# A change to a kernel

A Trainium2 kernel in raw Bass. Each change is traced through the code before it is run; then its result is given, and at the end why.

## The inputs

From the reference program:

~~~python
kernel_name = 'mk_xattn_ffn_d4_seqx_r8_913e8e'
~~~

The reference program's inputs, by name, type and shape:

~~~text
x: float32 [8, 256, 128]
ctx_1024: float32 [8, 64, 128]
L0_xattn_Wq: float32 [128, 128]
L0_xattn_Wkv: float32 [128, 16]
L0_xattn_Wo: float32 [128, 128]
L0_ffn_norm_g: float32 [128]
L0_ffn_norm_b: float32 [128]
L0_ffn_slot_g: float32 [128]
L0_ffn_slot_b: float32 [128]
L0_ffn_scale: float32 [1]
L0_ffn_slot_embeds: float32 [16, 64, 128]
L0_ffn_Wg: float32 [16, 128, 256]
L0_ffn_bg: float32 [16, 256]
L0_ffn_Wu: float32 [16, 128, 256]
L0_ffn_bu: float32 [16, 256]
L0_ffn_Wd: float32 [16, 256, 128]
L0_ffn_bd: float32 [16, 128]
L1_xattn_w_sim: float32 [384]
L1_xattn_b_sim: float32 [1]
L1_xattn_W_qv: float32 [512, 128]
L1_xattn_b_qv: float32 [128]
L1_ffn_gate_w: float32 [64, 128]
L1_ffn_gate_bias: float32 [64]
L1_ffn_Wg: float32 [64, 88, 128]
L1_ffn_Wu: float32 [64, 88, 128]
L1_ffn_Wd: float32 [64, 128, 88]
L1_ffn_Sg: float32 [176, 128]
L1_ffn_Su: float32 [176, 128]
L1_ffn_Sd: float32 [128, 176]
L2_xattn_Wq_w: float32 [128, 128]
L2_xattn_Wq_b: float32 [128]
L2_xattn_Wk_w: float32 [128, 128]
L2_xattn_Wk_b: float32 [128]
L2_xattn_Wv_w: float32 [128, 128]
L2_xattn_Wv_b: float32 [128]
L2_ffn_router_w: float32 [8, 128]
L2_ffn_w1: float32 [128, 1536]
L2_ffn_w2: float32 [1536, 128]
L3_xattn_Wk: float32 [128, 128]
L3_xattn_Wv: float32 [128, 128]
L3_xattn_bv: float32 [128]
L3_xattn_Wq: float32 [128, 128]
L3_xattn_bq: float32 [128]
L3_xattn_Wo: float32 [128, 128]
L3_xattn_bo: float32 [128]
L3_ffn_w1: float32 [512, 128]
L3_ffn_conv_w: float32 [512, 1, 3]
L3_ffn_conv_b: float32 [512]
L3_ffn_w2: float32 [128, 512]
~~~

## The kernel

This version passes the check below. Parts that the changes do not touch are left out, as marked.

~~~python
from contextlib import ExitStack
import concourse.bass as bass
from concourse import mybir
ALU = mybir.AluOpType
ACT = mybir.ActivationFunctionType
AX = mybir.AxisListType
F32 = mybir.dt.float32
BF16 = mybir.dt.bfloat16
F32R = mybir.dt.float32r
P = 128
B, N, D = 8, 256, 128
C = 64
T = B * N
NT = T // P
TB = N // P
# ... lines 16 to 40 left out
def build_program(nc, A, out):
    with ExitStack() as ctx:
        def sb(name, shape, dt=F32):
            return ctx.enter_context(nc.sbuf_tensor(name, shape, dt))
        def sem(name):
            return ctx.enter_context(nc.semaphore(name))
        psum = ctx.enter_context(nc.psum_tensor("psum", [P, 8, 512], F32))
        X = sb("X", [P, NT, D])
# ... lines 49 to 51 left out
        ident = sb("ident", [P, P])
# ... lines 53 to 56 left out
        scal = sb("scal", [P, 2])
        stats = sb("stats", [P, NT, 6])
        mv = sb("mv", [P, NT, 2])
        veps = sb("veps", [P, NT])
        rstd = sb("rstd", [P, NT])
# ... lines 62 to 68 stand in the diff
        wv0 = sb("wv0", [P, HD])
        wo0 = sb("wo0", [P, D])
        headmask = sb("headmask", [P, H0])
        seT = sb("seT", [P, ES])
        w1f = seT[:, 0:HID3]
# ... lines 74 to 96 left out
        xpad = xw[:, 0:2 * B * (N + 2)].rearrange("p (h t) -> p h t", h=2)
# ... lines 98 to 103 left out
        def carve(*shape, dt=F32):
            n = 1
            for k in shape:
                n *= k
            words = n if dt == F32 else (n + 1) // 2
            v = arena[:, taken[0]:taken[0] + words]
            taken[0] += words
            assert taken[0] <= ARENA, taken[0]
            if dt != F32:
                v = v.bitcast(dt)
            if len(shape) == 2:
                v = v.rearrange("p (a b) -> p a b", a=shape[0])
            elif len(shape) == 3:
                v = v.rearrange("p (a b c) -> p a b c", a=shape[0], b=shape[1])
            elif len(shape) == 4:
                v = v.rearrange("p (a b c d) -> p a b c d", a=shape[0], b=shape[1], c=shape[2])
            return v
        def bank(k):
            return psum[:, k, :]
# ... lines 123 to 143 left out
        taken[0] = eo_from
        eo = carve(NC0, B, D + 1)
        nmA = carve(NT)
        rinvA = carve(NT)
# ... lines 148 to 155 stand in the diff
        recB = carve(4, 2)
        taken[0] = at_experts
        eoT = carve(B, 2, S0)
        gel = carve(2, 512)
# ... lines 160 to 163 left out
        simT = carve(B // 2, N)
# ... lines 165 to 171 left out
        aT = carve(B // 2, N)
# ... lines 173 to 175 left out
        bt = carve(N)
        btn = carve(N)
# ... lines 178 to 297 left out
        et_sb = sem("et_sb")
        av_ready = sem("av_ready")
        y_ready = sem("y_ready")
        yT_ready = sem("yT_ready")
# ... lines 302 to 315 stand in the diff
        slots_mm = sem("slots_mm")
        slots_sb = sem("slots_sb")
        eg_ready = sem("eg_ready")
        eu_ready = sem("eu_ready")
# ... lines 320 to 365 left out
        down_done = sem("down_done")
        o1_done = sem("o1_done")
        ffn_tp = sem("ffn_tp")
        qk2_mm = sem("qk2_mm")
# ... lines 370 to 376 stand in the diff
        c3_mm = sem("c3_mm")
        c3_sb = sem("c3_sb")
        o2_sb = sem("o2_sb")
        wsum_done = sem("wsum_done")
# ... lines 381 to 400 left out
        def wide(ap, *shape):
            return ap.broadcast_to([P, *shape])
# ... lines 403 to 415 left out
        def logit_part(b, c0, n):
            return PT[:, c0:c0 + n, N * b:N * b + N]
# ... lines 418 to 423 left out
        def w2part(c, part):
            return w2all[:, c, P * part:P * part + P]
# ... lines 426 to 429 left out
        def padded(half, g):
            return xpad[:, half, :].rearrange("p (b n) -> p b n", b=B)[:, 2 * g:2 * g + 2, 1:N + 1]
# ... lines 432 to 434 left out
        def _(sp):
            xt = A["x"].rearrange("(t p) d -> p t d", p=P)
            for g in range(NG):
                sp.dma_start(X[:, 4 * g:4 * g + 4, :], xt[:, 4 * g:4 * g + 4, :]).then_inc(x_in[g], 16)
# ... lines 439 to 490 left out
            for g in range(NG):
                sp.wait_ge(x_done, 7 * NT + 4 * g + 4)
                sp.dma_start(ot[:, 4 * g:4 * g + 4, :], X[:, 4 * g:4 * g + 4, :]).then_inc(out_done, 16)
            sp.wait_ge(out_done, 16 * NG)
        @block.gpsimd
        def _(pool):
            step = [0]
            def then(ins):
                step[0] += 1
                ins.then_inc(pool_step, 1)
# ... lines 501 to 507 stand in the diff
                                    pattern=[[-1, P]], channel_multiplier=1))
            pool.memset(headmask[:, :], 1.0)
            then(pool.memset(ltmask[:, :, :], 1.0))
            then(pool.affine_select(out=headmask[:, :], in_=headmask[:, :], compare_op=ALU.is_ge, fill=0.0, base=0,
# ... lines 512 to 519 left out
            pool.tensor_copy(identb[:, :], ident[:, :]).then_inc(consts, 1)
            def ln_power(L, g):
                s = slice(4 * g, 4 * g + 4)
                pool.wait_ge(ln_var, NG * L + g + 1)
                if L != 1:
                    pool.tensor_tensor(rstd[:, s], veps[:, s], neghalf[:, s], ALU.pow).then_inc(ln_rstd, 1)
                    if applied_behind(L, g):
# ... lines 527 to 529 left out
                        then(pool.tensor_tensor(xn[:, s, :], X[:, s, :], wide(mv[:, s, 0:1], 4, D), ALU.subtract))
                        pool.tensor_tensor(xn[:, s, :], xn[:, s, :], wide(rstd[:, s].unsqueeze(2), 4, D), ALU.mult).then_inc(ln_xn, 1)
# ... lines 532 to 535 left out
                then(pool.tensor_tensor(rstd[:, s], rstd[:, s], epst[:, s], ALU.add))
# ... lines 537 to 601 left out
            def quantised_norm():
                def scaled(g):
                    s = slice(4 * g, 4 * g + 4)
                    pool.wait_ge(qi_done, 2 * g + 1)
                    pool.tensor_tensor(qa[:, s, :], xn[:, s, :], wide(qs3[:, s].unsqueeze(2), 4, D), ALU.mult).then_inc(ln_rstd, 1)
                for g in range(NG):
# ... lines 608 to 610 left out
                    then(pool.tensor_tensor(xn[:, s, :], X[:, s, :], wide(mv[:, s, 0:1], 4, D), ALU.subtract))
                    if g == 1:
                        scaled(0)
                    pool.tensor_tensor(xn[:, s, :], xn[:, s, :], wide(rstd[:, s].unsqueeze(2), 4, D), ALU.mult).then_inc(ln_xn, 1)
# ... lines 615 to 617 left out
            for L in range(LAYERS):
                if L == 7:
# ... lines 620 to 622 left out
                    pool.memset(edges[:, :, :, N + 1:N + 2].bitcast(F32), 0.0)
# ... lines 624 to 628 left out
                if L == 0:
                    pool.wait_ge(krep_done, 1)
                    for b in range(1, B, 2):
                        pool.tensor_tensor(kbd[:, b], wide(krep[:, b * C:(b + 1) * C].unsqueeze(1), H0, C),
                                           wide(headmask[:, :].unsqueeze(2), H0, C), ALU.mult).then_inc(kbd_done[1], 1)
                    pool.wait_ge(se_var, 1)
                    pool.tensor_tensor(srstd[:, 1, :], srstd[:, 0, :], neghalf[:, 0:ES // P], ALU.pow).then_inc(se_rstd, 1)
                if L == 1:
                    def shifted(n):
                        b, j = n // 4, n % 4
                        pool.wait_ge(row_sb, b + 1)
                        part = logit_part(b, 2 * j, 2)
                        pool.tensor_tensor(part, part, wide(row[:, :].unsqueeze(1), 2, N), ALU.subtract).then_inc(pt_shifted, 1)
                    for k in range(4 * B):
                        pool.wait_ge(brec_done, k + 1)
                        pool.tensor_tensor(qb[:, k % 4], qb[:, k % 4], wide(recB[:, k % 4].unsqueeze(2), 2, N), ALU.mult)\
# ... lines 645 to 652 left out
                if L == 2:
                    pool.wait_ge(ln_xn, NG * L + NG)
                    pool.tensor_tensor(X[:, :, :], X[:, :, :], wide(rows[:, ROW["qv1_b"], :].unsqueeze(1), NT, D), ALU.add)\
# ... lines 656 to 665 left out
                if L == 4:
# ... lines 667 to 669 left out
                    for part in range(3):
                        last = pool.affine_select(out=per_expert, in_=per_expert, compare_op=ALU.not_equal, fill=1.0, base=-E2 * part,
                                                  pattern=[[-1, E2], [0, P // 4]], channel_multiplier=1)
                        if part < 2:
# ... lines 674 to 678 left out
                if L == 6:
                    pool.wait_ge(ln_xn, NG * L + NG)
                    pool.tensor_tensor(X[:, :, :], X[:, :, :], wide(rows[:, ROW["o3_b"], :].unsqueeze(1), NT, D), ALU.add)\
# ... lines 682 to 686 left out
        def _(act):
            def copy(dst, src):
                return act.activation(dst, src, ACT.Copy)
            def load_table(func):
                act.activation(unused[:, :], epst[:, 0:1], func)
            def ln_evac_group(L, g):
                act.wait_ge(ln_tp, NG * L + g + 1)
                dst = xnT[:, 512 * g:512 * g + 512]
                if L == 1:
                    ins = act.activation(dst, bank(6 + g % 2), ACT.Identity, scale=cols[:, COL["norm_g"]:COL["norm_g"] + 1],
                                         bias=cols[:, COL["norm_b"]:COL["norm_b"] + 1])
                else:
                    ins = copy(dst, bank(6 + g % 2))
# ... lines 700 to 704 left out
            copy(krep, bank(0)).then_inc(krep_done, 1)
            act.wait_ge(consts, 1)
            vps = psum[:, 1, 0:B * HD].rearrange("p (b d) -> p b d", b=B)
            copy(vaug[0:C, :, 0, 0:HD], vps[0:C])
            copy(vaug[C:P, :, 1, 0:HD], vps[C:P]).then_inc(vaug_done, 1)
            ln_evac(0)
            for g in range(NG):
                act.wait_ge(q_mm, g + 1)
                act.activation(qT[:, 512 * g:512 * g + 512], bank(2 + g), ACT.Copy, scale=float(HD) ** -0.5).then_inc(q_sb, 1)
            for t in range(NT + 3):
                if t >= 3:
# ... lines 716 to 719 left out
                    copy(y0T[:, u % 2, :], psum[:, 7, 256:384]).then_inc(yT_sb, 1)
                if 1 <= t <= NT:
# ... lines 722 to 725 left out
                    copy(simET[:, u % 2, :], psum[:, 4:6, :].rearrange("p a n -> p (a n)")).then_inc(et_sb, 1)
                if t < NT:
# ... lines 728 to 730 left out
                    act.activation(simE[:, t % 2, :], simS[:, t % 2].rearrange("p h k -> p (h k)"), ACT.Exp).then_inc(exp_done, 1)
                if t == NT:
                    act.wait_ge(se_n, 2)
                    for g in range(2):
                        act.wait_ge(se_tp, g + 1)
                        act.activation(seT[:, 512 * g:512 * g + 512], bank(g), ACT.Identity, scale=slot_gs[:, 0:1], bias=slot_gs[:, 1:2])\
                            .then_inc(se_T, 1)
# ... lines 738 to 771 stand in the diff
                if q >= 8 and q % 4 == 0:
                    combine_exp(q // 4 - 2, 1)
                if q % 4 == 3 and q < 4 * B:
                    row_evac(q // 4)
# ... lines 776 to 779 left out
            def gate_up0_high(n, i, k, f):
# ... lines 781 to 783 left out
                copy(wgu_pair(f, 0), egu_part(k, f)).then_inc(wgu_hi, 1)
# ... lines 785 to 796 left out
            def eo_low(c):
                act.wait_ge(eoT_tp[0], c + 1)
                copy(eo[:, bass.ds(c, 1), 0:4, 0:D].rearrange("p a b o -> p (a b) o"), bank(6).rearrange("p (b o) -> p b o", o=D)).then_inc(eo_tok[0], 1)
# ... lines 800 to 824 left out
            load_table(ACT.Exp)
# ... lines 826 to 829 left out
            for q in range(B // 2):
# ... lines 831 to 833 left out
                for r in range(2):
                    own = slice(C * r, C * r + C)
                    last = act.activation(simT[own, q, :], psum[own, q, N * r:N * r + N], ACT.Identity, bias=dw2T[own, q:q + 1])
                last.then_inc(simT_sb, 1)
            for hf in range(2):
                act.wait_ge(sim_sub, hf + 1)
                act.activation(e1[:, 8 * hf:8 * hf + 8, :], s1[:, 8 * hf:8 * hf + 8, :], ACT.Exp).then_inc(sim_exp, 1)
            act.wait_ge(bt_max, 1)
            act.activation(bt[0:B, :], psum[0:B, 7, 0:N], ACT.Exp, bias=bsm[0:B, 0:1], accum_out=bsm[0:B, 1:2]).then_inc(bt_exp, 1)
            for hf in range(2):
                act.wait_ge(aT_tp, hf + 1)
                copy(aT[:, 2 * hf:2 * hf + 2, :], bank(2 + hf).rearrange("p (q n) -> p q n", q=2)).then_inc(aT_sb, 1)
            act.wait_ge(bt_tp, 2)
            copy(btT.rearrange("p (b w) -> p b w", b=B)[:, :, 0:2 * B:B],
                 psum[:, 7, 256:256 + TB * B].rearrange("p (k b) -> p b k", k=TB)).then_inc(btT_sb, 1)
            for g in range(NG):
                if g == 2:
                    act.wait_ge(hc_mm, 1)
                    copy(hc[0:B, :], psum[0:B, 7, 288:288 + D]).then_inc(hc_sb, 1)
                    act.wait_ge(hc_mm, 2)
                    copy(hcT, psum[:, 7, 416:416 + B]).then_inc(hc_sb, 1)
                act.wait_ge(hq_mm, g + 1)
                copy(hq_part(hqT, g), bank(HQ_BANKS[g]).rearrange("p (q n) -> p q n", q=2)).then_inc(hq_sb, 1)
            load_table(ACT.Sigmoid)
            for g in range(NG):
                r = slice(512 * g, 512 * g + 512)
                act.wait_ge(ln_tp, NG * 3 + g + 1)
                copy(xnT[:, r], bank(LN_BANKS[3][g])).then_inc(ln_xnT, 1)
                copy(norm_half(g, 0), bank(LN_BANKS[3][g])).then_inc(xh_hi, 1)
# ... lines 863 to 866 left out
            def gate_up1_high(c, slot, loaded):
# ... lines 868 to 870 left out
                copy(wgu[:, slot, 0, :], w1gu(slot)).then_inc(wgu_hi, 1)
            def down1_high(c, slot, loaded):
# ... lines 873 to 875 left out
                copy(wdn[:, slot, 0, :], w1dn(slot)).then_inc(wdn_hi, 1)
# ... lines 877 to 881 left out
            def hidden1_high(n, s):
# ... lines 883 to 885 left out
                copy(hh[:, s % 4, 0, :], h1[:, s % 2, :]).then_inc(hh_hi, 1)
# ... lines 887 to 889 left out
            copy(selr[:, :, :], sel1)
            for m in range(2 * NG):
                act.wait_ge(sg_ready, m + 1)
                act.activation(silS[0:I1, m, :], psum[0:I1, 3 + m % 2, :], ACT.Silu)
                copy(uS[0:I1, m, :], psum[0:I1, 5 + m % 2, :]).then_inc(sil_s, 1)
            silu1(0, 0)
            silu1(1, 1)
            for q in range(NG):
                act.wait_ge(rw_tp, q + 1)
                copy(rwr[:, 512 * q:512 * q + 512], bank(4 + q)).then_inc(rwr_hi, 1)
            for k in range(2 * RG):
                act.wait_ge(rb_mm, 2 * k + 1)
                copy(rwb[:, k // 2, 1024 * (k % 2):1024 * (k % 2) + 512], bank(4 + 2 * (k % 2))).then_inc(rb_sb[0], 1)
# ... lines 903 to 919 left out
            for q in range(NG):
# ... lines 921 to 924 left out
                copy(oT[:, 512 * q:512 * q + 512], bank(4 + q)).then_inc(o1_done, 1)
            def attention_tail(L, base):
                act.wait_ge(sim_sub, base + 3)
                for hf in range(2):
                    act.wait_ge(sim_sub, base + hf + 3)
                    act.activation(e2[:, 8 * hf:8 * hf + 8, :], s2[:, 8 * hf:8 * hf + 8, :], ACT.Exp).then_inc(sim_exp, 1)
                for g in range(NG):
                    act.wait_ge(e2_tp, 2 * base + g + 1)
                    copy(e2T[0:C, 512 * g:512 * g + 512], psum[0:C, 2 + g, :]).then_inc(e2_sb, 1)
            load_table(ACT.Exp)
# ... lines 935 to 938 left out
            for g in range(NG):
                r = slice(512 * g, 512 * g + 512)
                act.wait_ge(ln_tp, NG * 5 + g + 1)
                copy(xnT[:, r], bank(LN_BANKS[5][g])).then_inc(ln_xnT, 1)
                copy(norm_half(g, 0), bank(LN_BANKS[5][g])).then_inc(xh_hi, 1)
# ... lines 944 to 946 left out
            def up2_high(c):
                if c >= 2:
                    act.wait_ge(up_ready, DONE1 + NG * c - NG)
                copy(wgu[:, c % 2, 0, 0:P], w2part(c, 0)).then_inc(wgu_hi, 1)
            def down2_high(c):
                if c >= 2:
                    act.wait_ge(down_done, DONE1 + NG * c - NG)
                copy(wdn[:, c % 2, 0, :], w2part(c, 1)).then_inc(wdn_hi, 1)
            def hidden2_high(n):
# ... lines 956 to 958 left out
                copy(hh[:, n % 4, 0, :], h2[:, n % 2, :]).then_inc(hh_hi, 1)
# ... lines 960 to 963 left out
            for q in range(2):
                act.wait_ge(rw_tp, NG + q + 1)
                copy(cT[0:3 * E2, 1024 * q:1024 * q + 1024], bank(4 + q).bitcast(BF16)[0:3 * E2, :]).then_inc(rw_sb, 1)
            for k in range(4):
                act.wait_ge(rb_mm, NG * RG + 2 * k + 1)
                copy(cB[:, k // 2, 1024 * (k % 2):1024 * (k % 2) + 512], bank(4 + 2 * (k % 2))).then_inc(rb_sb[0], 1)
# ... lines 970 to 977 left out
            for q in range(NG):
                act.wait_ge(down_done, DONE1 + UNITS2 - NG + q + 1)
                copy(o2T[:, 512 * q:512 * q + 512], bank(4 + q)).then_inc(o2_sb, 1)
            act.wait_ge(w3_made, 1)
            for k in range(3):
                copy(hh[:, k, 0, :], w3f[:, k, :]).then_inc(w3_hi, 1)
            copy(cbias, convB[0:C, 3, :]).then_inc(w3_hi, 1)
            load_table(ACT.Exp)
# ... lines 986 to 988 left out
            for g in range(NG):
                act.wait_ge(c3_mm, g + 1)
                copy(c3T[:, 512 * g:512 * g + 512], bank((0, 1, 2, 3)[g])).then_inc(c3_sb, 1)
            load_table(ACT.Silu)
            def token_scale(g):
                act.wait_ge(qi_done, 2 * g + 2)
                for t in range(4 * g, 4 * g + 4):
                    last = act.activation(qa[:, t, :], qa[:, t, :], ACT.Copy, scale=rs3[:, t:t + 1])
                last.then_inc(xq_done, 1)
            def token_high(g):
                act.wait_ge(xq_tp, g + 1)
                copy(padded(0, g), bank(2 + g % 2).rearrange("p (b n) -> p b n", b=2)).then_inc(xq_hi, 1)
# ... lines 1001 to 1006 left out
            def scaled_pair(q):
# ... lines 1008 to 1010 left out
                for k in range(2):
                    last = act.activation(ga[:, q % 2, k, :], gt[:, q % 2, k, :], ACT.Copy, scale=qs4[:, 2 * q + k:2 * q + k + 1])
                last.then_inc(ga_done, 1)
            def integers_in(q):
# ... lines 1015 to 1017 left out
                copy(giT[:, q % 2].rearrange("p c n -> p (c n)"), bank(6).bitcast(BF16)).then_inc(gi_sb, 1)
# ... lines 1019 to 1035 left out
        def _(dve):
            step = [0]
            def then(ins):
                step[0] += 1
                ins.then_inc(dve_step, 1)
                dve.wait_ge(dve_step, step[0])
            def ln_stats(L, g):
# ... lines 1043 to 1047 left out
                for t in ts:
                    last = dve.bn_stats(stats[:, t, :], X[:, t, :])
# ... lines 1050 to 1054 left out
                dve.tensor_scalar(veps[:, s], mv[:, s, 1], EPS, None, ALU.add).then_inc(ln_var, 1)
            def ln_apply(L, g):
# ... lines 1057 to 1059 left out
                for t in range(4 * g, 4 * g + 4):
                    last = dve.tensor_scalar(xn[:, t, :], X[:, t, :], mv[:, t, 0:1], rstd[:, t:t + 1], ALU.subtract, ALU.mult)
# ... lines 1062 to 1085 left out
            def output_groups(L, base):
                for g in range(NG):
                    r = slice(4 * g, 4 * g + 4)
                    dve.wait_ge(ffn_tp, base + g + 1)
                    dve.tensor_tensor(X[:, r, :], bank(g).rearrange("p (t d) -> p t d", t=4), X[:, r, :], ALU.add).then_inc(x_done, 4)
# ... lines 1091 to 1094 left out
            def token_scales(g):
                r = slice(4 * g, 4 * g + 4)
                dve.wait_ge(ln_xn, NG * 7 + g + 1)
                then(dve.tensor_reduce(am3[:, r], xn[:, r, :], AX.X, ALU.max, apply_absolute_value=True))
# ... lines 1099 to 1102 left out
            def token_integers(g):
                r = slice(4 * g, 4 * g + 4)
                dve.wait_ge(ln_rstd, NG * 7 + g + 1)
                then(dve.tensor_scalar(qa[:, r, :], qa[:, r, :], MAGIC, MAGIC + 127.0, ALU.add, ALU.min))
# ... lines 1107 to 1118 left out
            for b in range(0, B, 2):
                dve.tensor_tensor(kbd[:, b], wide(krep[:, b * C:(b + 1) * C].unsqueeze(1), H0, C),
                                  wide(headmask[:, :].unsqueeze(2), H0, C), ALU.mult).then_inc(kbd_done[0], 1)
# ... lines 1122 to 1128 left out
            dve.tensor_scalar(srstd[:, 0, :], smv[:, :, 1], EPS, None, ALU.add).then_inc(se_var, 1)
# ... lines 1130 to 1134 left out
            for t in range(NT + 3):
                if t < NT:
                    dve.wait_ge(sim_ready, t + 1)
                    sim = psum[:, 2 * (t % 2):2 * (t % 2) + 2, :].rearrange("p a (h k) -> p (a h) k", k=C)
                    then(dve.tensor_reduce(mx0[:, t % 2, :], sim, AX.X, ALU.max))
                    if t >= 2:
                        dve.wait_ge(exp_done, t - 1)
                    dve.tensor_tensor(simS[:, t % 2], sim, wide(mx0[:, t % 2, :].unsqueeze(2), H0, C), ALU.subtract).then_inc(sim_used, 1)
                if t >= 3:
                    u = t - 3
                    dve.wait_ge(out_ready, u + 1)
                    dve.tensor_tensor(X[:, u, :], X[:, u, :], psum[:, 7, 0:D], ALU.add).then_inc(x_done, 1)
                    norm_behind(1, u)
                if 2 <= t <= NT + 1:
# ... lines 1149 to 1153 left out
                        dve.wait_ge(yT_ready, u - 1)
                    dve.tensor_tensor(y0[:, u % 2], av[:, :, 0:HD], wide(rden0[:, u % 2, :].unsqueeze(2), H0, HD), ALU.mult)\
                        .then_inc(y_ready, 1)
            def bmax(k):
# ... lines 1158 to 1187 stand in the diff
                if b >= 1:
                    dve.wait_ge(slots_mm, 2 * b - 1 + j // 2)
                dve.tensor_copy(qt[:, :, N * j:N * j + N], bank(4 + j % 2).rearrange("p (a n) -> p a n", a=TB)).then_inc(qt_sb, 1)
            bmax(0)
# ... lines 1192 to 1198 stand in the diff
                    brec(q + 1)
                qt_evac(q // 4, q % 4)
# ... lines 1201 to 1207 stand in the diff
                if later(e, 2):
                    dve.wait_ge(eu_ready, e * 2 - 2)
                slots_e = slotsT[:, bass.ds(e, 1), :, :].rearrange("p a b s -> p (a b s)")
                r = slice(512 * k, 512 * k + 512)
# ... lines 1212 to 1214 left out
            def hidden0(n, e, f):
# ... lines 1216 to 1219 left out
                dve.scalar_tensor_tensor(h0[:, f, :], bank(2 + f), ebias[:, bass.ds(e, 1), 2 + f:3 + f].rearrange("p a b -> p (a b)"),
                                         gel[:, f, :], ALU.add, ALU.mult).then_inc(h0_done, 1)
# ... lines 1222 to 1243 left out
            for t in range(NT):
                dve.wait_ge(comb_ready, t + 1)
                then(dve.reciprocal(rinvA[:, t:t + 1], psum[:, 2 + t % 4, D:D + 1]))
                dve.scalar_tensor_tensor(X[:, t, :], psum[:, 2 + t % 4, 0:D], rinvA[:, t:t + 1], X[:, t, :], ALU.mult, ALU.add)\
# ... lines 1248 to 1251 left out
            dve.tensor_scalar(cw, ctxT[:, :], cols[:, COL["w_sim3"]:COL["w_sim3"] + 1], cols[:, COL["w_sim1"]:COL["w_sim1"] + 1],
                              ALU.mult, ALU.add).then_inc(cw_done, 1)
            for hf in range(2):
# ... lines 1255 to 1257 left out
                then(dve.tensor_reduce(mx1[:, r], sim, AX.X, ALU.max))
                dve.tensor_copy(mx1b.rearrange("p (a q r) -> p q a r", a=TB, q=B // 2)[:, 2 * hf:2 * hf + 2],
                                mx1[:, r].rearrange("p (q a r) -> p q a r", q=2, a=TB))
                dve.tensor_tensor(s1[:, r, :], sim, wide(mx1[:, r].unsqueeze(2), 8, C), ALU.subtract).then_inc(sim_sub, 1)
            for hf in range(2):
                r = slice(8 * hf, 8 * hf + 8)
                dve.wait_ge(sim_exp, hf + 1)
                then(dve.tensor_reduce(den1[:, r], e1[:, r, :], AX.X, ALU.add))
                then(dve.reciprocal(rden1[:, r], den1[:, r]))
                dve.tensor_tensor(e1n[:, r, :], e1[:, r, :], wide(rden1[:, r].unsqueeze(2), 8, C), ALU.mult).then_inc(e1_norm, 1)
                if hf == 0:
                    dve.wait_ge(bt_tp, 1)
                    dve.tensor_reduce(bsm[0:B, 0:1], psum[0:B, 7, 0:N], AX.X, ALU.max, negate=True).then_inc(bt_max, 1)
# ... lines 1271 to 1273 left out
            for g in range(NG):
                dve.wait_ge(hq_sb, g + 1)
                dve.tensor_tensor(hq_part(xhT, g), hq_part(hqT, g), hq_part(xnT, g), ALU.mult).then_inc(xh_done, 1)
                if g == 1:
                    dve.wait_ge(hc_sb, 2)
                    for b in range(B):
                        last = dve.tensor_scalar(xcT[:, N * b:N * b + N], xnT[:, N * b:N * b + N], hcT[:, b:b + 1], None, ALU.mult)
# ... lines 1281 to 1283 left out
            for t in range(NT):
                dve.wait_ge(qv_ready, t + 1)
                dve.tensor_tensor(X[:, t, :], psum[:, 3 + t % 3, 0:D], X[:, t, :], ALU.add).then_inc(x_done, 1)
                norm_behind(3, t)
            def routing():
                dve.wait_ge(rl_sig, 2)
                then(dve.tensor_tensor(sfc, sc1, wide(gbias[:, :].unsqueeze(1), NT, E1), ALU.add))
# ... lines 1291 to 1304 left out
                then(dve.tensor_tensor(gs.rearrange("p t g -> p (t g)"), hi[:, :, at], lo[:, :, at], ALU.add))
# ... lines 1306 to 1308 left out
                then(dve.memset(topg[:, :, 4:8], 3.0e38))
                for t in range(NT):
                    last = dve.match_replace(gkeep[:, t, :], topg[:, t, :], gs[:, t, :], -3.0e38)
                then(last)
                then(dve.tensor_tensor(gkeep, gs, gkeep, ALU.not_equal))
                then(dve.tensor_tensor(t1.rearrange("p t (g j) -> p t g j", j=8), sfc.rearrange("p t (g j) -> p t g j", j=8),
                                       wide(gkeep.unsqueeze(3), NT, 8, 8), ALU.mult))
# ... lines 1316 to 1318 left out
                for t in range(NT):
                    last = dve.match_replace(t2[:, t, :], top8[:, t, :], t1[:, t, :], -3.0e38)
# ... lines 1321 to 1323 left out
                then(dve.tensor_reduce(rsum1[:, 0, :], t3, AX.X, ALU.add))
                then(dve.tensor_scalar(rsum1[:, 0, :], rsum1[:, 0, :], 1e-20, None, ALU.add))
                then(dve.reciprocal(rsum1[:, 1, :], rsum1[:, 0, :]))
                then(dve.tensor_scalar(rsum1[:, 1, :], rsum1[:, 1, :], 2.5, None, ALU.mult))
                for k in range(2):
                    last = dve.tensor_tensor(rw[:, :, k, :], t3, wide(rsum1[:, 1, :].unsqueeze(2), NT, E1), ALU.mult)
# ... lines 1330 to 1364 left out
            def project(L, base, qb_, kb_, vrow, mm):
# ... lines 1366 to 1368 left out
                else:
                    dve.tensor_scalar(k2T, bank(0), cols[:, kb_:kb_ + 1], None, ALU.add).then_inc(qk2_sb, 1)
                if L == 4:
                    weight_scales()
                for g in range(NG):
                    dve.wait_ge(qk2_mm, mm + g + 2)
                    dve.tensor_scalar(q2T[:, 512 * g:512 * g + 512], bank(2 + g), cols[:, qb_:qb_ + 1], float(D) ** -0.5, ALU.add, ALU.mult)\
                        .then_inc(qk2_sb, 1)
                dve.wait_ge(v2_mm, mm // 5 + 1)
                dve.tensor_tensor(v2[0:C], psum[0:C, 6:8, :].rearrange("p a (b d) -> p (a b) d", d=D),
                                  rows[0:C, vrow, :].unsqueeze(1).broadcast_to([C, B, D]), ALU.add).then_inc(v2_sb, 1)
            def softmax(base):
                for hf in range(2):
# ... lines 1382 to 1384 left out
                    then(dve.tensor_reduce(mx2[:, r], sim, AX.X, ALU.max))
                    dve.tensor_tensor(s2[:, r, :], sim, wide(mx2[:, r].unsqueeze(2), 8, C), ALU.subtract).then_inc(sim_sub, 1)
                for hf in range(2):
                    r = slice(8 * hf, 8 * hf + 8)
                    dve.wait_ge(sim_exp, base + hf + 3)
                    then(dve.tensor_reduce(den2[:, r], e2[:, r, :], AX.X, ALU.add))
                    then(dve.reciprocal(rden2[:, r], den2[:, r]))
            both = (w1f[:, :], w2f[:, :, :].rearrange("p c o -> p (c o)"))
            def weight_sums():
                for k in range(2):
                    last = dve.tensor_reduce(wsum[:, k:k + 1], both[k], AX.X, ALU.add, apply_absolute_value=True)
# ... lines 1396 to 1400 left out
            def integer_weights():
                for k in range(2):
                    last = dve.tensor_scalar(wa[:, k, :], both[k], wr[:, k:k + 1], MAGIC, ALU.mult, ALU.add)
# ... lines 1404 to 1413 left out
            for t in range(NT):
                dve.wait_ge(av2_ready, t + 1)
                dve.scalar_tensor_tensor(X[:, t, :], psum[:, t % 4, 0:D], rden2[:, t:t + 1], X[:, t, :], ALU.mult, ALU.add)\
# ... lines 1417 to 1424 left out
            dve.tensor_tensor(rs2[:, 0, :], best2[:, :, 0], best2[:, :, 1], ALU.add)
            then(dve.memset(best2[:, :, 2:8], 3.0e38))
            dve.tensor_scalar(rs2[:, 0, :], rs2[:, 0, :], 1e-20, None, ALU.add)
            for t in range(NT):
                last = dve.match_replace(rest2[:, t, :], best2[:, t, :], pr2[:, t, :], -3.0e38)
# ... lines 1430 to 1433 left out
            then(dve.tensor_tensor(cw2, cw2, wide(rs2[:, 1, :].unsqueeze(2), NT, E2), ALU.mult))
# ... lines 1435 to 1474 left out
            for t in range(NT):
                dve.wait_ge(av2_ready, NT + t + 1)
                dve.scalar_tensor_tensor(X[:, t, :], psum[:, 4 + t % 4, 0:D], rden2[:, t:t + 1], X[:, t, :], ALU.mult, ALU.add)\
                    .then_inc(x_done, 1)
                norm_behind(7, t)
            def quant_scale(q):
                r = slice(2 * q, 2 * q + 2)
                dve.wait_ge(g3_done, 2 * q + 2)
                then(dve.tensor_reduce(am4[:, r], gt[:, q % 2], AX.X, ALU.max, apply_absolute_value=True))
# ... lines 1484 to 1487 left out
            def integers(q):
                dve.wait_ge(ga_done, q + 1)
                then(dve.tensor_scalar(ga[:, q % 2], ga[:, q % 2], MAGIC, MAGIC + 127.0, ALU.add, ALU.min))
# ... lines 1491 to 1494 left out
            def outputs3(q):
                dve.wait_ge(l2_ready, q + 1)
                for k in range(2):
                    t = 2 * q + k
                    dve.scalar_tensor_tensor(X[:, t, :], psum[:, 7, P * k:P * k + P], rs4[:, t:t + 1], X[:, t, :], ALU.mult, ALU.add)\
# ... lines 1500 to 1514 left out
        def _(pe):
# ... lines 1516 to 1521 left out
            def ln_transpose(L, g):
# ... lines 1523 to 1531 left out
                for j in range(4):
                    last = pe.transpose(psum[:, into, P * j:P * j + P], xn[:, 4 * g + j, :], ident[:, :])
# ... lines 1534 to 1548 left out
            for t in range(NT + 3):
                if t < NT:
                    b = t // TB
# ... lines 1552 to 1559 left out
                if t == NT:
                    pe.wait_ge(se_n, 2)
                    pe.wait_ge(sim_used, NT - 1)
                    for g in range(2):
                        for j in range(4):
                            last = pe.transpose(psum[:, g, P * j:P * j + P], slot_n[:, 4 * g + j, :], ident[:, :])
                        last.then_inc(se_tp, 1)
                if t >= 3:
# ... lines 1568 to 1571 left out
                    pe.transpose(psum[:, 7, 256:384], y0[:, u % 2].rearrange("p h k -> p (h k)"), ident[:, :]).then_inc(yT_ready, 1)
                if 1 <= t <= NT:
# ... lines 1574 to 1576 left out
                    for j in range(H0 // 2):
                        last = pe.transpose(psum[:, 4 + j // 4, P * (j % 4):P * (j % 4) + P], simE[:, u % 2, P * j:P * j + P], ident[:, :])
# ... lines 1579 to 1585 left out
                if 2 <= t <= NT + 1:
                    u = t - 2
                    b = u // TB
# ... lines 1589 to 1595 left out
                    last.then_inc(av_ready, 1)
            for g in range(NG - 1):
                ln_transpose(1, g)
            pe.wait_ge(x_done, NT)
            def logits_slots(k):
# ... lines 1601 to 1607 stand in the diff
                last.then_inc(bl_ready, 1)
            def dispatch_T(k):
                b, j = k // 4, k % 4
                pe.wait_ge(bnorm_done, k + 1)
                if k >= 2:
                    pe.wait_ge(qt_sb, k - 1)
                for a in range(TB):
# ... lines 1615 to 1635 stand in the diff
                    if b:
                        pe.wait_ge(slots_sb, 2 * (b - 1) + hf + 1)
                    else:
                        pe.wait_ge(ln_xnT, 2 * NG)
                last = mm(bank(6 + hf), xn[:, 2 * b + a, :], qt[:, a, 512 * hf:512 * hf + 512], a == 0, a == TB - 1)
                if a == TB - 1:
# ... lines 1642 to 1645 left out
            logits_slots(1)
            logits_slots(2)
            for q in range(4 * B + 2):
                if q < 4 * B:
                    dispatch_T(q)
# ... lines 1651 to 1657 stand in the diff
                    shift_row(q // 4)
            pe.wait_ge(slots_sb, 2 * B)
            def gate_up0(n, k, f):
                slots_e = slice(512 * k, 512 * k + 512)
# ... lines 1662 to 1675 left out
            def outputs_T(c):
                pe.wait_ge(eo_sb, c * 2 + 2)
                for hf in range(2):
                    if later(c, 1):
                        pe.wait_ge(eo_tok[hf], c)
                    for j in range(4):
                        last = pe.transpose(psum[:, 6 + hf, P * j:P * j + P], eoT[:, 4 * hf + j].rearrange("p e s -> p (e s)"), ident[:, :])
# ... lines 1683 to 1702 left out
            pe.wait_ge(pt_sb, 2 * B)
            for t in range(NT):
                b = t // TB
# ... lines 1706 to 1716 left out
            def sim_T(q):
                pe.wait_ge(simT_sb, q + 2)
                for a in range(TB):
                    last = pe.transpose(psum[:, 4 + q // 2, 256 * (q % 2) + P * a:256 * (q % 2) + P * a + P],
                                        simT[:, q, P * a:P * a + P], ident[:, :])
# ... lines 1722 to 1737 left out
            for a in range(TB):
                last = pe.transpose(psum[0:B, 7, P * a:P * a + P], mx1b[:, B * a:B * a + B], ident[:, :])
            last.then_inc(bt_tp, 1)
            for u in range(NT // 2):
                pe.wait_ge(e1_norm, u // 4 + 1)
                last = pe.transpose(psum[:, 2 + u // 4, P * (u % 4):P * (u % 4) + P],
                                    e1n[:, 2 * u:2 * u + 2, :].rearrange("p r j -> p (r j)"), ident[:, :])
# ... lines 1745 to 1747 left out
            for a in range(TB):
                last = pe.transpose(psum[:, 7, 256 + B * a:256 + B * a + B], btn[0:B, P * a:P * a + P], ident[0:B, 0:B])
            last.then_inc(bt_tp, 1)
            def attended(b):
# ... lines 1752 to 1754 left out
                last = mm(psum[:, HQ_BANKS[2 * (q // 2) + r], N * (q % 2):N * (q % 2) + N], ctx_tok[own, q, :], aT[own, q, :])
# ... lines 1756 to 1764 left out
            for b in range(B // 2, B):
                if b == B - 2:
                    pe.wait_ge(hc_sb, 1)
                    pe.transpose(psum[:, 7, 416:416 + B], hc[0:B, :], ident[0:B, 0:B]).then_inc(hc_mm, 1)
# ... lines 1769 to 1808 left out
            def routing_rows():
                pe.wait_ge(rw_done, 1)
                for q in range(NG):
                    for j in range(4):
                        last = pe.transpose(psum[:, 4 + q, P * j:P * j + P], rw[:, 4 * q + j].rearrange("p k e -> p (k e)"), ident[:, :])
# ... lines 1814 to 1852 left out
            for g in range(NG):
                pe.wait_ge(o1_done, g + 1)
                for j in range(4):
                    last = pe.transpose(psum[:, g, P * j:P * j + P], oT[:, 512 * g + P * j:512 * g + P * j + P], ident[:, :])
# ... lines 1857 to 1865 left out
            def scores(base):
                for t in range(NT):
                    b = t // TB
# ... lines 1869 to 1873 left out
                for t in range(NT):
                    pe.wait_ge(sim_exp, base + t // 8 + 3)
                    last = pe.transpose(psum[0:C, 2 + t // 4, P * (t % 4):P * (t % 4) + P], e2[:, t, :], ident[:, :])
# ... lines 1877 to 1884 left out
            for t in range(NT):
                b = t // TB
# ... lines 1887 to 1945 left out
            for g in range(NG):
                pe.wait_ge(o2_sb, g + 1)
                for j in range(4):
                    last = pe.transpose(psum[:, g, P * j:P * j + P], o2T[:, 512 * g + P * j:512 * g + P * j + P], ident[:, :])
# ... lines 1950 to 1955 left out
            for b in range(B):
# ... lines 1957 to 1960 left out
                last = mm(psum[:, (0, 1, 2, 3)[g], N * (b % 2):N * (b % 2) + N], v2[0:C, b, :], e2T[0:C, N * b:N * b + N])
# ... lines 1962 to 1968 left out
            def tokens_T(g):
# ... lines 1970 to 1972 left out
                for j in range(4):
                    last = pe.transpose(psum[:, 2 + g % 2, P * j:P * j + P], qa[:, 4 * g + j, :], ident[:, :])
                last.then_inc(xq_tp, 1)
            def first3(t):
                g, at = t // 4, (N + 2) * (t // 2) + P * (t % 2)
# ... lines 1978 to 2021 left out
def kernel(**inputs):
# ... lines 2023 to 2092 left out
    return r.results[0]["out"].reshape(B, N, D)
~~~

## The check

Each version is built for the chip and then run in the instruction-level simulator with its race detector on. The run must end, and the outputs must be finite and agree with the reference within bounds. A version can fail by a data race, a semaphore race, a deadlock, NaN or inf, wrong values, a read of memory that it has not written, or a refusal by the build. The simulator fills memory that was never written with NaN and refuses most reads of bytes that still belong to an earlier tile.

## Change 1, to the kernel above

~~~diff
--- before.py
+++ after.py
@@ -62,7 +62,6 @@
         rtmp = sb("rtmp", [P, NT])
         neghalf = sb("neghalf", [P, NT])
         unused = sb("unused", [P, 1])
-        zero = sb("zero", [P, 1])
         epst = sb("epst", [P, NT])
         wq0 = sb("wq0", [P, D])
         wk0 = sb("wk0", [P, D])
@@ -148,8 +147,8 @@
         at_experts = taken[0]
         qb = carve(4, 2, N)
         qt = carve(TB, ES)
-        least = carve(2, N)
-        least1 = carve(N)
+        most = carve(2, N)
+        most1 = carve(N)
         row = carve(N)
         nmB = carve(4, 2)
         sumB = carve(4, 2)
@@ -302,14 +301,15 @@
         yT_sb = sem("yT_sb")
         out_ready = sem("out_ready")
         bl_ready = sem("bl_ready")
+        logits_sb = sem("logits_sb")
         bmax_done = sem("bmax_done")
         bexp_done = sem("bexp_done")
         brec_done = sem("brec_done")
         bnorm_done = sem("bnorm_done")
         bT_ready = sem("bT_ready")
         qt_sb = sem("qt_sb")
-        least_done = sem("least_done")
-        least_mm = sem("least_mm")
+        most_done = sem("most_done")
+        most_mm = sem("most_mm")
         row_sb = sem("row_sb")
         pt_shifted = sem("pt_shifted")
         pt_sb = sem("pt_sb")
@@ -370,7 +370,6 @@
         qk2_sb = sem("qk2_sb")
         v2_mm = sem("v2_mm")
         v2_sb = sem("v2_sb")
-        rden2_done = sem("rden2_done")
         e2_tp = sem("e2_tp")
         e2_sb = sem("e2_sb")
         av2_ready = sem("av2_ready")
@@ -501,7 +500,6 @@
                 pool.wait_ge(pool_step, step[0])
             pool.memset(neghalf[:, :], -0.5)
             pool.memset(epst[:, :], EPS)
-            pool.memset(zero[:, :], 0.0)
             pool.memset(ones[:, :], 1.0)
             then(pool.memset(ident[:, :], 0.0))
             then(pool.affine_select(out=ident[:, :], in_=ident[:, :], compare_op=ALU.not_equal, fill=1.0, base=0,
@@ -738,34 +736,40 @@
             for g in range(NG - 1):
                 ln_evac_group(1, g)
             act.wait_ge(x_done, NT)
+            def logits_evac(k):
+                act.wait_ge(bl_ready, k + 1)
+                copy(logit_part(k // 4, 2 * (k % 4), 2), bank(k % 3).rearrange("p (c n) -> p c n", c=2)).then_inc(logits_sb, 1)
             def bexp(k):
                 act.wait_ge(bmax_done, k + 1)
                 if k >= 4:
                     act.wait_ge(bT_ready, k - 3)
                 for c in range(2):
-                    last = act.activation(qb[:, k % 4, c, :], logit_part(k // 4, 2 * (k % 4) + c, 1).rearrange("p a n -> p (a n)"), ACT.Exp, scale=-1.0,
+                    last = act.activation(qb[:, k % 4, c, :], psum[:, k % 3, N * c:N * c + N], ACT.Exp,
                                           bias=nmB[:, k % 4, c:c + 1], accum_out=sumB[:, k % 4, c:c + 1])
                 last.then_inc(bexp_done, 1)
             def row_evac(b):
-                act.wait_ge(least_mm, 2 * b + 2)
+                act.wait_ge(most_mm, 2 * b + 2)
                 if b >= 1:
                     act.wait_ge(pt_shifted, 4 * b)
                 copy(row, psum[:, 3, N:2 * N]).then_inc(row_sb, 1)
             def combine_exp(b, hf):
                 act.wait_ge(pt_shifted, 4 * b + 2 * hf + 2)
                 part = logit_part(b, 4 * hf, 4)
-                act.activation(part, part, ACT.Exp, scale=-1.0).then_inc(pt_sb, 1)
+                act.activation(part, part, ACT.Exp).then_inc(pt_sb, 1)
             def slots_evac(b, hf):
                 act.wait_ge(slots_mm, 2 * b + hf + 1)
                 act.activation(slotsT[:, 8 * hf:8 * hf + 8, b, :], bank(6 + hf).rearrange("p (e s) -> p e s", s=S0), ACT.Identity,
                                scale=cols[:, COL["norm_g"]:COL["norm_g"] + 1], bias=cols[:, COL["norm_b"]:COL["norm_b"] + 1])\
                     .then_inc(slots_sb, 1)
+            logits_evac(0)
             bexp(0)
             ln_evac_group(1, NG - 1)
-            bexp(1)
-            bexp(2)
+            for k in (1, 2):
+                logits_evac(k)
+                bexp(k)
             for q in range(4 * B + 5):
                 if q + 3 < 4 * B:
+                    logits_evac(q + 3)
                     bexp(q + 3)
                 if q >= 6 and q % 4 == 2:
                     combine_exp(q // 4 - 1, 0)
@@ -1158,30 +1162,26 @@
                 dve.wait_ge(bl_ready, k + 1)
                 if k >= 4:
                     dve.wait_ge(bexp_done, k - 3)
-                for c in range(2):
-                    last = dve.tensor_tensor_reduce(
-                        out=logit_part(k // 4, 2 * (k % 4) + c, 1).rearrange("p a n -> p (a n)"), in0=psum[:, k % 3, N * c:N * c + N],
-                        in1=wide(zero[:, :], N), scale=-1.0, scalar=3.0e38, op0=ALU.add, op1=ALU.min,
-                        accum_out=nmB[:, k % 4, c:c + 1])
-                last.then_inc(bmax_done, 1)
+                dve.tensor_reduce(nmB[:, k % 4, :], bank(k % 3).rearrange("p (c n) -> p c n", c=2), AX.X, ALU.max, negate=True)\
+                    .then_inc(bmax_done, 1)
             def brec(k):
                 dve.wait_ge(bexp_done, k + 1)
                 if k >= 4:
                     dve.wait_ge(bnorm_done, k - 3)
                 dve.reciprocal(recB[:, k % 4, :], sumB[:, k % 4, :]).then_inc(brec_done, 1)
             def shift(b):
-                dve.wait_ge(least_mm, 2 * b + 1)
-                dve.tensor_reduce(nmA[:, TB * b:TB * b + TB], psum[:, 3, 0:N].rearrange("p (a n) -> p a n", a=TB), AX.X, ALU.min)\
-                    .then_inc(least_done, 1)
-            def least_logits(k):
+                dve.wait_ge(most_mm, 2 * b + 1)
+                dve.tensor_reduce(nmA[:, TB * b:TB * b + TB], psum[:, 3, 0:N].rearrange("p (a n) -> p a n", a=TB), AX.X, ALU.max)\
+                    .then_inc(most_done, 1)
+            def most_logits(k):
                 b, j = k // 4, k % 4
                 if j:
-                    dve.wait_ge(bmax_done, k + 1)
-                    then(dve.tensor_tensor(least, logit_part(b, 0, 2) if j == 1 else least, logit_part(b, 2 * j, 2), ALU.min))
+                    dve.wait_ge(logits_sb, k + 1)
+                    then(dve.tensor_tensor(most, logit_part(b, 0, 2) if j == 1 else most, logit_part(b, 2 * j, 2), ALU.max))
                 if j == 3:
                     if b >= 1:
-                        dve.wait_ge(least_mm, 2 * b)
-                    dve.tensor_tensor(least1, least[:, 0, :], least[:, 1, :], ALU.min).then_inc(least_done, 1)
+                        dve.wait_ge(most_mm, 2 * b)
+                    dve.tensor_tensor(most1, most[:, 0, :], most[:, 1, :], ALU.max).then_inc(most_done, 1)
             def qt_evac(b, j):
                 k = 4 * b + j
                 dve.wait_ge(bT_ready, k + 1)
@@ -1192,7 +1192,7 @@
             ln_apply(1, NG - 1)
             bmax(1)
             bmax(2)
-            least_logits(1)
+            most_logits(1)
             brec(0)
             for q in range(4 * B):
                 if q + 1 < 4 * B:
@@ -1201,7 +1201,7 @@
                 if q + 3 < 4 * B:
                     bmax(q + 3)
                 if q + 2 < 4 * B:
-                    least_logits(q + 2)
+                    most_logits(q + 2)
                 if q % 4 == 3:
                     shift(q // 4)
             def slot_halves(e, k):
@@ -1601,7 +1601,7 @@
                 b, j = k // 4, k % 4
                 pe.wait_ge(ln_xnT, NG + b // 2 + 1)
                 if k >= 3:
-                    pe.wait_ge(bmax_done, k - 2)
+                    pe.wait_ge(bexp_done, k - 2)
                 for c in range(2):
                     ch = 2 * j + c
                     last = mm(psum[:, k % 3, N * c:N * c + N], seT[:, P * ch:P * ch + P], xnT[:, N * b:N * b + N])
@@ -1615,21 +1615,21 @@
                     for c in range(2):
                         last = pe.transpose(psum[:, 4 + j % 2, N * a + P * c:N * a + P * c + P], qb[:, k % 4, c, P * a:P * a + P], ident[:, :])
                 last.then_inc(bT_ready, 1)
-            def least_T(b):
-                pe.wait_ge(least_done, 2 * b + 1)
+            def most_T(b):
+                pe.wait_ge(most_done, 2 * b + 1)
                 if b >= 1:
-                    pe.wait_ge(least_done, 2 * b)
+                    pe.wait_ge(most_done, 2 * b)
                 for a in range(TB):
-                    last = pe.transpose(psum[:, 3, P * a:P * a + P], least1[:, P * a:P * a + P], ident[:, :])
-                last.then_inc(least_mm, 1)
+                    last = pe.transpose(psum[:, 3, P * a:P * a + P], most1[:, P * a:P * a + P], ident[:, :])
+                last.then_inc(most_mm, 1)
             def shift_row(b):
-                pe.wait_ge(least_done, 2 * b + 2)
+                pe.wait_ge(most_done, 2 * b + 2)
                 if b >= 1:
                     pe.wait_ge(row_sb, b)
                 for a in range(TB):
                     t = TB * b + a
                     last = mm(psum[:, 3, N + P * a:N + P * a + P], nmA[:, t:t + 1].broadcast_to([P, P]), ident[:, :])
-                last.then_inc(least_mm, 1)
+                last.then_inc(most_mm, 1)
             def slots_part(b, hf, a):
                 if a == 0:
                     pe.wait_ge(qt_sb, 4 * b + 2 * hf + 2)
@@ -1651,7 +1651,7 @@
                     if q + 3 < 4 * B:
                         logits_slots(q + 3)
                 if q % 4 == 2:
-                    least_T(q // 4)
+                    most_T(q // 4)
                 if q >= 2:
                     slots_part((q - 2) // 4, (q - 2) % 4 // 2, q % 2)
                 if q % 4 == 3:
~~~

### Trace

1. The hunks, in order:
   - The SBUF tensor `zero` [P, 1] and its Pool memset go.
   - The arena carves `least`, `least1` become `most`, `most1`, with equal shapes.
   - Semaphore `logits_sb` is added, `least_done`/`least_mm` are renamed, and `rden2_done` is dropped.
   - ACT gains `logits_evac(k)`, which copies bank k%3 into PT. `bexp(k)` now reads bank k%3 with scale 1, and `combine_exp` loses scale -1.
   - DVE `bmax` becomes one negated max reduction into `nmB`. `shift` and `most_logits` use max, and the latter waits on `logits_sb`.
   - PE `logits_slots(k)` waits on `bexp_done` instead of `bmax_done`. `least_T` becomes `most_T`, and `shift_row` uses the renamed semaphores.

2. Names. Do the removed names have users left? The printed uses of `zero` are the memset and the old `in1`, and both go. `rden2_done` has no printed user; `softmax` orders `rden2` through `then(...)`. Any use in an omitted line is not visible. Space shrinks by one small tensor, and the carve sizes stay.

3. Signs. The old code stored PT = -l and nmB = min(-l) = -max(l), and exp used scale -1 with that bias. The new code stores PT = l and nmB = -max(l) by `negate=True`, and exp uses l + nmB <= 0. `most` is the max over chunks, `most1` folds its two halves, `shift` reduces the transposed values by max, and the row is that max. Pool computes part - row <= 0, and `combine_exp` exponentiates with scale 1. The old -(-l - min(-l)) equals l - max(l). The values agree and nothing overflows.

4. Shapes. `bank(k % 3)` viewed as [P, 2, N] with N = 256 covers 512 fp32, one bank. Reducing over X gives [P, 2], matching `nmB[:, k % 4, :]`. `logit_part(b, 2j, 2)` is [P, 2, 256], equal to the copied source. `psum[:, k % 3, N*c:N*c+N]` is [P, 256], as is the qb slice. ScalarE and VectorE may both read PSUM, and there is one PSUM tensor input per instruction.

5. Bank reuse. Chunk 3 goes into bank 0: PE waits `bexp_done >= 1`, which `bexp(0)` raises after its second activation. `logits_evac(0)` stands before it on ACT, whose queue the Trainium skill (PSUM page) calls strict FIFO, and `bexp(0)` waited for `bmax_done >= 1`. Hence all three readers of bank 0 precede the write. Middle: k = 17 waits 15, that is `bexp(14)`, also bank 2. Last: k = 31 waits 29, `bexp(28)`, bank 1. All hold.

6. SBUF slots. `bmax(4)` writes nmB slot 0 after `bexp_done >= 1`, so the bias has been read. `bexp(4)` writes qb slot 0 after `bT_ready >= 1`. sumB slot 0 is reused by `bexp(4)`: is `brec(0)` finished? `bT_ready` 1 comes from `dispatch_T(0)`, which waits `bnorm_done` 1, and Pool's normalisation waits `brec_done` 1. That closes the slot.

7. PT contents. `most_logits(1)` waits `logits_sb >= 2`, so chunks 0 and 1 are copied before both are read. `most_logits(31)` waits 32. Pool's in-place subtraction waits `row_sb >= b+1`, and `row_evac(b)` follows `most_mm` 2b+2, which follows `shift(b)`, which follows every `most_logits` of that batch. ACT's writes for chunk 4b+3 are issued at q = 4b, before `row_evac(b)` at q = 4b+3, and DVE has already waited on their count. The final exp waits on `pt_shifted`. The first PT write moves from DVE to ACT, but it still follows `act.wait_ge(x_done, NT)` and a `bl_ready` raised after PE's own wait on x_done.

8. Deadlock. Does DVE now wait for an ACT copy that sits behind something DVE must supply?
   - Start: ACT does evac 0, `bexp(0)` (bmax 0 precedes on DVE), LN group 3, then evac 1, `bexp(1)`, evac 2, `bexp(2)`. DVE does bmax 0, apply, bmax 1, bmax 2, then waits for `logits_sb` 2. PE issues chunks 1 and 2 without needing that wait. It proceeds.
   - q = 0: PE's chunk 3 needs `bexp(0)`. ACT does evac 3 and then needs bmax 3, which DVE reaches after `brec(1)` and qt_evac(0). `brec(1)` needs `bexp(1)`, issued earlier. `most_logits(2)` needs evac 2, issued earlier.
   - q = 3: ACT does evac 6, `bexp(6)`, then `row_evac(0)`, which needs `most_mm` 2. DVE does bmax 6, `most_logits(5)` (evac 5 was at q = 2), then `shift(0)`. `most_mm` 1 came from PE at q = 2 and `most_done` 1 from DVE at q = 1. PE then issues `shift_row(0)`. No cycle.
   - q = 6: `combine_exp(0, 0)` waits `pt_shifted >= 2`; Pool's interleaving lines are omitted. ACT has issued `bexp(9)` by then, and DVE can pass `most_logits(9)`, so Pool's supply of brec values runs well ahead.
   - q = 31: `most_logits` has stopped at q = 29, evac at q = 28, and `row_evac(7)` gets `most_mm` 16 after `shift(7)`. It ends.

9. Bank 3. `most_T(b+1)` writes columns 0:N while `row_evac(b)` reads N:2N of the same bank. `most_done` 2b+3 now depends on `logits_sb` 4b+8, whose copy at ACT q = 4b+4 comes after `row_evac(b)` at q = 4b+3. That pair is ordered.

10. Semaphores. `logits_sb` is raised by ACT alone, in order. `most_done` is raised by DVE alone and `most_mm` by PE alone. Every threshold can be met in one way only.

11. Simultaneous reads. `logits_evac(k)` and `bmax(k)` both wait only for `bl_ready >= k+1`, so ACT and DVE read bank k%3 over all 128 partitions with nothing between them. The Trainium skill (PSUM page) states that ScalarE-read against VectorE-read in one bank and quadrant raises a collision on silicon. Both are reads, so the bytes do not depend on their order. The check names a PSUM bank conflict under races; whether its detector counts two reads is not settled by the printed lines. This stays open.

12. Weighing. Signs, slots, counts and progress close. The riskiest new access is the paired read of bank k%3 by `logits_evac` and `bmax`. The overwrite of that bank is closed by `pe.wait_ge(bexp_done, k - 2)`, and the pair itself conflicts only if read against read is counted. The forecast is a pass, with a race on that bank as the main alternative.

Verdict before the run: it passes the check (chance of passing: 66 in 100).

### Result

The version failed with a data race.

~~~text
PsumBankConflict: PSUM bank conflict (core 0): Activation READ(psum) and the earlier DVE READ(psum) both use PSUM bank 0, partitions 0-31, and nothing orders them: the earlier instruction is DVE instruction #211 and engine Activation is only synchronized with DVE instructions through #201.
Prior Instruction I-2936 : DVE TensorReduce wait:S[bl_ready]>=1 out=[dt.float32@arena_set+29792:[[29900, 128], [1, 2]]] in=[dt.float32@psum_set:[[4096, 128], [256, 2], [1, 256]]] op=AluOpType.max axis=AxisListType.X negate=True  update:S[bmax_done]++1
Current Instruction I-1124 : ACT Activation wait:S[bl_ready]>=1 out=[dt.float32@arena_set:[[29900, 128], [2048, 2], [1, 256]]] in=[dt.float32@psum_set:[[4096, 128], [1, 512]], 0, 1, 0] func=ActivationFunctionType.Copy  update:S[logits_sb]++1
~~~

## Trying a fix

Step 11 found it: I-2936, `bmax(0)`'s DVE reduction, and I-1124, `logits_evac(0)`'s ACT copy, read bank 0 after the same `bl_ready` >= 1. The repair makes `logits_evac(k)` wait for `bmax_done` >= k + 1, which follows `bl_ready` and covers every chunk.

~~~diff
--- before.py
+++ after.py
@@ -738,5 +738,5 @@
             act.wait_ge(x_done, NT)
             def logits_evac(k):
-                act.wait_ge(bl_ready, k + 1)
+                act.wait_ge(bmax_done, k + 1)
                 copy(logit_part(k // 4, 2 * (k % 4), 2), bank(k % 3).rearrange("p (c n) -> p c n", c=2)).then_inc(logits_sb, 1)
             def bexp(k):
~~~

DVE raises `bmax_done` k + 1 after its read, which itself waited for the matmuls, so the copy follows both. No new cycle appears: `bexp(k)`, next on ACT, already needs that count, and `bmax(k)` stands on DVE before any wait for `logits_sb` k + 1. Bank 3 is ordered through `most_done` and `most_mm`. The remaining risk is a second fault in PT or in left-out lines, which the first report hid; a pass is likely. Chance of passing: 88 in 100.

The patched version passed the check.

The pass confirms that waiting for `bmax_done` k + 1 clears the reported conflict and that no second failure was hidden behind it; no other repair was tried, and the patched version was not run on a chip. The patch cures the fault. It gives up the overlap of the copy with `bmax(k)`, which was the conflict itself; the rest of the change stays.

## Why change 1 failed

The deciding rule is in the message and in the Trainium skill's PSUM page: two different engines may not access one bank and quadrant at the same time, reads against reads included. One increment of `bl_ready` released both readers. Before the change only `bmax` read the bank, since `bexp` read PT. By that page's measurement, a run on a chip would risk `PSUM_COLLISION` and wrong data whenever the reads overlap.

The trace in hindsight. Step 11 found the exact pair, then left it open: "whether its detector counts two reads is not settled by the printed lines." It had just cited the page's rule that such a pair collides. Its argument that "the bytes do not depend on their order" ignores the same page, which says that colliding readers mostly get wrong data. The step also says "The check names a PSUM bank conflict under races", but the printed check names only a data race and a semaphore race. Step 12 then forecast a pass, although the two equal waits and the rule were enough for the opposite verdict.

Step 11's "both wait only for `bl_ready >= k+1`" is not exact either: from k = 4 on, `bmax(k)` also waits for `bexp_done` k - 3. That wait orders it behind an earlier chunk's exp and not against `logits_evac(k)`, so the pair stays unordered. Step 5 orders the three readers against PE's next write, and `bexp(k)` behind the other two, but it does not order `logits_evac(k)` against `bmax(k)`.

Step 8's finding of no deadlock agrees with the patched version's pass, although the patched version has one wait changed.

To carry over. When a change lets a second engine access a PSUM bank and quadrant, check that its accesses are ordered against the first engine's, reads against reads included. A shared wait on the producer does not order them.
